# A change to a kernel

A Trainium2 kernel in raw Bass. Each change is traced through the code before it is run; then its result is given, and at the end why.

## The inputs

From the reference program:

~~~python
kernel_name = 'mk_flamingo_gated_d2_seqx_r8_e60e9b'
~~~

The reference program's inputs, by name, type and shape:

~~~text
x: float32 [16, 56, 128]
ctx_1024: float32 [16, 1500, 128]
mask_1x1xSxS2_ik0: int32 [1, 1, 56, 1500]
g_xattn: float32 [2]
g_ffn: float32 [2]
L0_xattn_Wq: float32 [128, 1024]
L0_xattn_bq: float32 [1024]
L0_xattn_Wk: float32 [128, 1024]
L0_xattn_bk: float32 [1024]
L0_xattn_Wv: float32 [128, 1024]
L0_xattn_bv: float32 [1024]
L0_xattn_Wo: float32 [1024, 128]
L0_xattn_bo: float32 [128]
L0_ffn_Wg: float32 [128, 8]
L0_ffn_W1: float32 [8, 128, 512]
L0_ffn_b1: float32 [8, 512]
L0_ffn_W2: float32 [8, 512, 128]
L0_ffn_b2: float32 [8, 128]
L1_xattn_w_q: float32 [128, 128]
L1_xattn_w_k: float32 [128, 128]
L1_xattn_w_v: float32 [128, 128]
L1_xattn_w_o: float32 [128, 128]
L1_ffn_Wr: float32 [8, 128]
L1_ffn_W1: float32 [8, 512, 128]
L1_ffn_W2: float32 [8, 128, 256]
~~~

## The kernel

This version passes the check below. Parts that the changes do not touch are left out, as marked.

~~~python
import concourse.bass as bass
from concourse import mybir
from contextlib import ExitStack
F32 = mybir.dt.float32
BF16 = mybir.dt.bfloat16
I32 = mybir.dt.int32
ALU = mybir.AluOpType
ACT = mybir.ActivationFunctionType
AX = mybir.AxisListType.X
P = 128
NB, NQ, C = 16, 56, 128
NK = 1500
KC, KP = 12, 125
H = 16
TOK = NB * NQ
HALF = TOK // 2
TILES = H * NQ // P
STEPS = NB * TILES
PAIR = 2 * TILES
BANKK = 500
DH0, DH1 = 64, 8
E = 8
FF0, FF1 = 512, 256
TOPK = TOK * 2 // E
EPS = 1e-5
T1 = H // 2
R1 = 2 * NQ
STEPS1 = NB * T1
W1T = 2 * DH1
VW = W1T + 1
KS_ROWS = 107
SHIFT_ROW = 96
KS_LOADS = 16 * 3 * T1
STACK = (0, 32, 64)
FIRST_ITEM = (0, 2, 4, 6, 7)
SECOND_ITEM = {0: 1, 1: 3, 2: 5, 4: 8}
MASK_ROWS = ((16, 0, 16), (48, 16, 16), (80, 32, 16), (99, 48, 8))
MASKED = -float(2 ** 100)
SHIFTS = [27, 23, 19, 15, 11, 7, 3, 0]
def least(eng, sem, value):
    if isinstance(value, int) and value <= 0:
        return
    eng.wait_ge(sem, value)
def apart(eng, done):
    eng.wait_ge(done, 1)
def first_loop_last(eng, count, body):
    body(0)
    with eng.Fori(1, count - 1) as i:
        body(i)
    body(count - 1)
def flamingo(nc, x, ctx_d, mask_d, g_xattn, g_ffn, Wq, bq, Wk, bk, Wv, bv, Wo, bo,
             Wg, W1, b1, W2, b2, w_q, w_k, w_v, w_o, Wr, V1, V2, out):
    stack = ExitStack()
    with stack:
        def sb(name, shape, dt=F32):
            return stack.enter_context(nc.sbuf_tensor(name, shape, dt))
        sems = {}
        def sem(name):
            if name not in sems:
                sems[name] = stack.enter_context(nc.semaphore(name))
            return sems[name]
        xT = sb("xT", [P, TOK])
        xn = sb("xn", [P, TOK])
        sq = sb("sq", [P, TOK])
# ... lines 65 to 80 left out
        tril = sb("tril", [P, E, E])
        rep = sb("repeat_ident", [NQ, HALF], BF16)
        keep = sb("keep", [NQ, 2])
        repk = sb("repeat_keep", [NQ, HALF], BF16)
        ones_q = sb("ones_q", [NQ, P], BF16)
        place_m = sb("place_mask_rows", [NQ, 112], BF16)
        parity_c = sb("parity_columns", [P, 2])
        parity_r = sb("parity_rows", [R1, W1T])
        merge = sb("merge_rows", [R1, NQ])
        tail = sb("tail_rows", [3, NK], BF16)
        mbias = sb("mask_bias", [NQ, NK], BF16)
        stage = sb("stage", [P, 2, FF0])
        wl1 = sb("L1_proj", [P, 4, C])
        wl1T = sb("L1_proj_T", [P, 4, C])
        woT = wl1T[:, 3, :]
        kvs = sb("kv_split", [P, 2, 2, C], BF16)
        bias_c = sb("bias_columns", [P, 64])
        U = sb("U", [P, H])
        qbias = sb("qbias", [P, H])
        prod = sb("bq_bk", [P, H])
        rrow = sq[0:H, :]
        rtile = sb("rtile", [STEPS, P])
        rcol = sb("rcol", [P, STEPS])
        crow = sb("crow", [H, 1])
        mx = sb("mx", [P, 4])
        mh = sb("minus_max_halves", [R1, 2, 2], BF16)
        on1 = sb("outputs_scaled1", [R1, T1 * W1T])
        identb = sb("ident_bf16", [P, P], BF16)
        nb = sb("nb", [P, 2])
        sums = sb("sums", [P, 2, 3])
        den = sb("den", [P, 2])
        gates = sb("gates", [P, 4])
        eps_c = sb("eps", [P, 1])
# ... lines 114 to 129 left out
        cols = sb("cols", [P, 8])
# ... lines 131 to 149 left out
        ks = qflat[:, 0:2 * T1 * NK].rearrange("p (a j n) -> p a j n", a=2, j=T1)
        kT = qflat[:, 2 * T1 * NK:2 * T1 * NK + 2 * NK].rearrange("p (a n) -> p a n", a=2)
        qs = W12[:, :, :, :].rearrange("p a b n -> p (a b n)")[:, 0:STEPS1 * R1]
        pt1 = pr32[0:KP, 0:2 * KC * R1].rearrange("p (a n) -> p a n", a=2)
        vals = [m[0:KP, :, :].rearrange("p a n -> p (a n)").bitcast(F32)[:, 0:KC * T1 * VW].rearrange(
            "p (c j w) -> p c j w", c=KC, j=T1) for m in (Ms, Ns)]
        wqs = stage[:, :, :].rearrange("p a n -> p (a n)").bitcast(BF16)[:, 0:2 * T1 * 112].rearrange(
            "p (a j m) -> p a j m", a=2, j=T1)
        aT = xn[:, :]
        mask_i = pr32[0:NQ, 0:NK].bitcast(I32)
        r_dram = nc.dram_tensor("r_rows", [NB, H, NQ], F32, kind="Internal").ap()
        ps = stack.enter_context(nc.psum_tensor("ps", [P, 8 * 512], F32))
        def bank(k, n=512, p=P):
            return ps[0:p, k * 512:k * 512 + n]
        block = stack.enter_context(nc.Block())
        def fold_part(dst, a, g):
            v = dst[:, a, :].rearrange("p (a c s n) -> p a c s n", a=2, s=2, n=C)
            return v[:, g % 4 // 2, :, g % 2, :]
        BQ, BK, BV, BO, OB = 0, 8, 16, 24, 25
        def blocks_of(name, n, width=P):
            return [raw[name][:, width * k:width * (k + 1)] for k in range(n)]
# ... lines 171 to 186 left out
        NG = len(groups)
        split_before = [sum(g[4] is not None for g in groups[:k]) for k in range(NG + 1)]
        def context_load(sp, b, parity, want):
            sp.dma_start(cx[:, parity, :], ctx_d[b].rearrange("(p c) d -> p (c d)", c=KC)).then_inc(sem("ld_cx"), 16)
        @block.sync
        def _(sp):
# ... lines 193 to 211 left out
            def pair(i):
                for m in range(2):
                    if not (isinstance(i, int) and i == 0 and m == 0):
                        sp.wait_ge(sem("a0_O"), PAIR * i + TILES * m)
                    context_load(sp, (2 * i + m + 1) % NB if isinstance(i, int) else 2 * i + (m + 1), (m + 1) % 2, 0)
# ... lines 217 to 219 left out
            sp.wait_ge(sem("a0_O"), STEPS)
            sp.dma_start(cx[:, 1, :], ctx_d[1].rearrange("(p c) d -> p (c d)", c=KC)).then_inc(sem("ldc1"), 16)
            sp.wait_ge(sem("x_2"), 2)
            sp.wait_ge(sem("mbias"), 1)
            for a in range(2):
                for r0, q0, nq in MASK_ROWS:
                    sp.dma_start(ks[r0:r0 + nq, a], mbias[q0:q0 + nq, :].unsqueeze(1).broadcast_to([nq, T1, NK])
                                 ).then_inc(sem(f"ks_fixed{a}"), 16)
                sp.dma_start(ks[SHIFT_ROW:SHIFT_ROW + 3, a], tail[:, :].unsqueeze(1).broadcast_to([3, T1, NK])
                             ).then_inc(sem(f"ks_fixed{a}"), 16)
            def stack_keys(parity):
                for r0, part in zip(STACK, (0, 0, 1)):
                    for j in range(T1):
                        sp.dma_start(ks[r0:r0 + W1T, parity, j, :], kT[W1T * j:W1T * (j + 1), part, :]
                                     ).then_inc(sem(f"ks{parity}"), 16)
            sp.wait_ge(sem("k0_lo"), 3)
            stack_keys(0)
            def pair1(i):
                for m in range(2):
                    b = 2 * i + m
                    if not (isinstance(i, int) and b >= NB - 2):
                        least(sp, sem("p_lo"), 6 * b - 3)
                        sp.dma_start(cx[:, m, :], ctx_d[2 * i + (m + 2)].rearrange("(p c) d -> p (c d)", c=KC)
                                     ).then_inc(sem(f"ldc{m}"), 16)
                    if not (isinstance(i, int) and b == NB - 1):
                        sp.wait_ge(sem("p_lo"), 12 * i + (6 * m + 6))
                        stack_keys(1 - m)
            first_loop_last(sp, NB // 2, pair1)
            sp.wait_ge(sem("out_rows"), 2)
            sp.dma_start(out.rearrange("b q c -> (b q) c").rearrange("(t p) c -> p t c", p=P),
                         xn[:, :].rearrange("p (t c) -> p t c", c=C)).then_inc(sem("stored"), 16)
            sp.wait_ge(sem("stored"), 16)
        @block.gpsimd
        def _(pool):
            chain = [0]
            def link(ins):
                chain[0] += 1
                ins.then_inc(sem("pool_chain"), 1)
                pool.wait_ge(sem("pool_chain"), chain[0])
            def small(dst, src, name="ld_small"):
                pool.dma_start(dst, src).then_inc(sem(name), 16)
# ... lines 261 to 273 left out
            pool.affine_select(out=ident[:, :], in_=ident[:, :], compare_op=ALU.not_equal, fill=1.0, base=0,
                               pattern=[[-1, P]], channel_multiplier=1).then_inc(sem("ident"), 1)
            pool.wait_ge(sem("ident"), 1)
            pool.tensor_copy(identb[:, :], ident[:, :])
            pool.memset(mean_w[:, :], 1.0 / C)
            pool.memset(eps_c[:, :], EPS)
            pool.memset(ones_c[:, :], 1.0)
            link(pool.memset(prod[:, :], 0.0))
            for t in (parity_c, parity_r, ones_q, tail):
                pool.memset(t[:, :], 1.0)
            pool.memset(merge[:, :], 0.0)
            pool.memset(place_m[:, :], 0.0)
            pool.memset(tril[:, :, :], 1.0)
            link(pool.memset(block1[:, :], 1.0))
            link(pool.memset(rep[:, :], 0.0))
            blk = block1[:, :].rearrange("p (b j) -> p b j", j=16)
            link(pool.affine_select(out=blk, in_=blk, compare_op=ALU.is_ge, fill=0.0, base=0,
                                    pattern=[[-16, 8], [0, 16]], channel_multiplier=1))
            link(pool.affine_select(out=blk, in_=blk, compare_op=ALU.is_ge, fill=0.0, base=15,
                                    pattern=[[16, 8], [0, 16]], channel_multiplier=-1))
            for r0 in STACK:
                v = parity_c[r0:r0 + W1T, 0:1]
                link(pool.affine_select(out=v, in_=v, compare_op=ALU.is_ge, fill=0.0, base=DH1 - 1,
                                        pattern=[[0, 1]], channel_multiplier=-1))
                v = parity_c[r0:r0 + W1T, 1:2]
                link(pool.affine_select(out=v, in_=v, compare_op=ALU.is_ge, fill=0.0, base=-DH1,
                                        pattern=[[0, 1]], channel_multiplier=1))
            for s_, v in enumerate((parity_r[:, 0:DH1], parity_r[:, DH1:W1T])):
                link(pool.affine_select(out=v, in_=v, compare_op=ALU.is_ge, fill=0.0, base=-NQ if s_ else NQ - 1,
                                        pattern=[[0, DH1]], channel_multiplier=1 if s_ else -1))
                link(pool.affine_select(out=merge[:, :], in_=merge[:, :], compare_op=ALU.not_equal, fill=1.0, base=-NQ * s_,
                                        pattern=[[-1, NQ]], channel_multiplier=1))
            for r0, q0, nq in MASK_ROWS:
                v = place_m[:, r0:r0 + nq]
                link(pool.affine_select(out=v, in_=v, compare_op=ALU.not_equal, fill=1.0, base=-q0,
                                        pattern=[[-1, nq]], channel_multiplier=1))
            link(pool.affine_select(out=tril[:, :, :], in_=tril[:, :, :], compare_op=ALU.is_ge, fill=0.0, base=-1,
                                    pattern=[[1, E], [-1, E]], channel_multiplier=0))
# ... lines 312 to 316 left out
            pool.memset(valid[:, 0:7], 1.0)
            pool.iota(pj[:, :], pattern=[[0, 16]], base=0, channel_multiplier=1).then_inc(sem("consts"), 1)
            pool.wait_ge(sem("folds0"), 8)
            def split_expert(e):
# ... lines 321 to 327 left out
                for k, ws in enumerate((W1s, W2s)):
                    pool.wait_ge(sem(f"ld_stage{k}"), 16 * (e + 1))
                    pool.tensor_copy(ws[:, 0, bass.ds(e * FF0, FF0)], stage[:, k, :]).then_inc(sem("w_hi"), 1)
                    pool.wait_ge(sem("w_hi"), 2 * e + (k + 1))
                    pool.tensor_tensor(ws[:, 1, bass.ds(e * FF0, FF0)], stage[:, k, :],
                                       ws[:, 0, bass.ds(e * FF0, FF0)], ALU.subtract).then_inc(sem("w_lo"), 1)
            first_loop_last(pool, E, split_expert)
            pool.wait_ge(sem("prep_a"), NG)
# ... lines 336 to 347 left out
                def lows(e):
                    for k in range(units):
                        pool.wait_ge(sem(f"f{L}_hi"), units * e + (k + 1))
                        pool.tensor_tensor(hid_s[:, 1, k % 4, :], hid[:, k % 4, :], hid_s[:, 0, k % 4, :],
                                           ALU.subtract).then_inc(sem(f"f{L}_lo"), 1)
                first_loop_last(pool, E, lows)
        def head_view(a, h, half):
            v = qo[:, a, :].rearrange("c (b h q) -> c b h q", h=H, q=NQ)
            return v[:, 8 * half:8 * half + 8, h, :]
        def three(pe, dst, w, m, start=True, stop=True):
            pe.matmul(dst, w(0), m(0), start=start, stop=False, skip_group_check=True)
            pe.matmul(dst, w(0), m(1), start=False, stop=False, skip_group_check=True)
            return pe.matmul(dst, w(1), m(0), start=False, stop=stop, skip_group_check=True)
        def pe_norm(pe, k):
            for h in range(2):
                if k:
                    pe.wait_ge(sem(f"x_{k}"), h + 1)
                pe.matmul(bank(h, HALF), mean_w[:, :], xT[:, HALF * h:HALF * (h + 1)],
                          start=True, stop=True).then_inc(sem("n_mean"), 1)
            for h in range(2):
                pe.wait_ge(sem("n_sq"), 2 * k + h + 1)
                pe.matmul(bank(2 + h, HALF), mean_w[:, :], sq[:, HALF * h:HALF * (h + 1)],
                          start=True, stop=True).then_inc(sem("n_var"), 1)
        def pe_fold_queries(pe, L):
            pe.wait_ge(sem("n_lo"), 2)
            pe.wait_ge(sem("M0"), 4)
            def two_heads(i):
                for k in range(4):
                    h, half = 2 * i + k // 2, k % 2
                    least(pe, sem(f"q{L}_lo"), 4 * i + (k - 3))
                    three(pe, bank(4 + k, HALF), lambda a: Ms[:, a, bass.ds(h * C, C)],
                          lambda a: xn_s[:, a, HALF * half:HALF * (half + 1)]).then_inc(sem(f"q{L}"), 1)
            first_loop_last(pe, H // 2, two_heads)
        def scores_bank(pe, L, s, n, j):
            parity = (n // TILES) % 2
            for k, (a, b) in enumerate(((0, 0), (0, 1), (1, 0))):
                last = pe.matmul(bank(j, BANKK), qo[:, a, bass.ds(s * P, P)], cT[:, parity, b, BANKK * j:BANKK * (j + 1)],
                                 start=k == 0, stop=k == 2)
            last.then_inc(sem(f"a{L}_S"), 1)
# ... lines 387 to 430 left out
        def pe_attention(pe, L):
            pe.wait_ge(sem(f"q{L}_lo"), 2 * H)
            for j in range(3):
                scores_bank(pe, L, 0, 0, j)
            def pair(i):
                for n in range(PAIR):
                    pe_step(pe, L, i, n)
            first_loop_last(pe, NB // 2, pair)
            pe.wait_ge(sem(f"a{L}_on"), STEPS)
            pe.transpose(bank(6 + (STEPS - 1) % 2)[:, 384:512], o_n[:, (STEPS - 1) % 2, :], ident[:, :]
                         ).then_inc(sem(f"a{L}_OT"), 1)
        def keys_mm(pe, dst, parity, g):
            return three(pe, dst, lambda a: kvs[:, a, 0, :], lambda a: cT[:, parity, a, BANKK * g:BANKK * (g + 1)])
        def values_mm(pe, dst, parity, g):
            for c in range(4):
                k = 4 * g + c
                last = three(pe, dst[0:KP, C * c:C * (c + 1)], lambda a: cT[:, parity, a, KP * k:KP * (k + 1)],
                             lambda a: kvs[:, a, 1, :])
            return last
        def pe_stack_queries(pe):
            pe.wait_ge(sem("n_lo"), 6)
            def two_tiles(i):
                for k in range(4):
                    j, half = 2 * i + k // 2, k % 2
                    least(pe, sem("qs_lo"), 4 * i + (k - 3))
                    dst = bank(4 + k, HALF, KS_ROWS)
                    three(pe, dst, lambda a: wqs[:, a, j, 0:KS_ROWS] if isinstance(j, int) else
                          wqs[:, a].rearrange("p j m -> p (j m)")[:, bass.ds(j * 112, KS_ROWS)],
                          lambda a: xn_s[:, a, HALF * half:HALF * (half + 1)], stop=False)
                    pe.matmul(dst, place_m[:, 0:KS_ROWS], rep[:, :], start=False, stop=True, skip_group_check=True
                              ).then_inc(sem("qs_mm"), 1)
            first_loop_last(pe, T1 // 2, two_tiles)
        def tile_scores(pe, tau, n):
            j, parity = n % T1, n // T1 % 2
            for g in range(3):
                last = pe.matmul(bank(g, BANKK, R1), qs[0:KS_ROWS, bass.ds(tau * R1, R1)],
                                 ks[0:KS_ROWS, parity, j, BANKK * g:BANKK * (g + 1)], start=True, stop=True)
                if g:
                    last.then_inc(sem("b_Sq"), 1)
        def ahead(i, n, d):
            return not (isinstance(i, int) and 2 * T1 * i + n + d >= STEPS1)
        def prepares(i, n):
            return not (isinstance(i, int) and 2 * i + n // T1 == NB - 1)
        def next_item(pe, i, n, k):
            b = 2 * i + n // T1
            par = 1 - n // T1
            if k == 0:
                least(pe, sem("p_hi"), 9 * b)
                pe.wait_ge(sem(f"ldc{par}"), 16 * i + 16)
            elif k <= 6:
                pe.wait_ge(sem("p_lo"), 6 * b + k)
# ... lines 482 to 484 left out
                least(pe, sem("om_done"), b)
# ... lines 486 to 494 left out
        def pe_step1(pe, i, n):
# ... lines 496 to 498 left out
            if ahead(i, n, 2):
                pe.wait_ge(sem("b_m"), tau + 2)
                if j == T1 - 2:
                    pe.wait_ge(sem(f"ks{1 - n // T1}"), KS_LOADS * (i + n // T1) + KS_LOADS)
                tile_scores(pe, tau + 2, (n + 2) % (2 * T1))
            for g in range(3):
                least(pe, sem("b_E"), 3 * tau + (g - 2))
                if g == 0:
                    pe.wait_ge(sem("b_sh"), tau + 1)
                if g == 2 and ahead(i, n, 1):
                    shift(pe, tau + 1, n + 1)
# ... lines 510 to 519 left out
                next_item(pe, i, n, SECOND_ITEM[j])
            if j == 3 and not (isinstance(b, int) and b == 0):
                if prep:
                    pe.wait_ge(sem("p_hi"), 9 * b + 7)
                else:
                    pe.wait_ge(sem("p_hi"), 9 * (NB - 1))
                merge_outputs(pe, b)
        def shift(pe, tau, n):
            pe.wait_ge(sem("b_h"), tau + 1)
            pe.transpose(bank(5)[0:2, 4 * R1:4 * R1 + R1 // 2].bitcast(BF16), mh[:, n % 2, :], identb[0:R1, 0:R1]
                         ).then_inc(sem("b_shT"), 1)
        def outputs(pe, i, n):
            tau = 2 * T1 * i + n
            t = (n - 1) % (2 * T1)
            j, par = t % T1, t // T1
            pe.wait_ge(sem("b_E"), 3 * tau)
            if j == 0:
                least(pe, sem("on_done"), 2 * i + n // T1)
            for k in range(KC):
                last = pe.matmul(bank(6)[0:R1, VW * j:VW * (j + 1)], pt1[:, t % 2, R1 * k:R1 * (k + 1)],
                                 vals[par][:, k, j, :], start=k == 0, stop=k == KC - 1)
            last.then_inc(sem("b_O"), 1)
        def merge_outputs(pe, b):
            pe.wait_ge(sem("on_done"), b)
            pe.matmul(bank(7, NQ), on1[:, :], merge[:, :], start=True, stop=True).then_inc(sem("om_mm"), 1)
        def pe_attention1(pe):
            pe.wait_ge(sem("qs_lo"), 2 * T1)
            pe.wait_ge(sem("v_ones"), 1)
            for a in range(2):
                pe.wait_ge(sem(f"ks_fixed{a}"), 80)
            pe.wait_ge(sem("ks0"), KS_LOADS)
            tile_scores(pe, 0, 0)
            pe.wait_ge(sem("b_m"), 1)
            tile_scores(pe, 1, 1)
            shift(pe, 0, 0)
            def pair(i):
                for n in range(2 * T1):
                    pe_step1(pe, i, n)
            first_loop_last(pe, NB // 2, pair)
            outputs(pe, NB // 2, 0)
            pe.wait_ge(sem("om_done"), NB - 1)
            merge_outputs(pe, NB)
        def pe_project(pe, L):
            pe.wait_ge(sem(f"a{L}_olo"), STEPS)
            pe.wait_ge(sem("N0"), 4)
            for half in range(2):
                for h in range(H):
                    last = three(pe, bank(4 + half, HALF).rearrange("p (b q) -> p b q", q=NQ), lambda a: Ns[:, a, h * C:(h + 1) * C],
                                 lambda a: head_view(a, h, half), start=h == 0, stop=h == H - 1)
                last.then_inc(sem(f"proj{L}"), 1)
        def pe_experts(pe, L):
# ... lines 571 to 585 left out
            def expert(e):
                for k in range(units):
# ... lines 588 to 597 left out
                    if L == 0 and k == 4:
                        pe.wait_ge(sem("tk_flag"), e + 1)
                        pe.matmul(bank(0, 1), block1[:, :], flag[:, 0:1], start=True, stop=True).then_inc(sem("tk_sum"), 1)
            if L == 0:
                pe.wait_ge(sem("w_lo"), 2 * E)
# ... lines 603 to 679 left out
            pe.wait_ge(sem("om_done"), NB)
# ... lines 681 to 699 left out
        def act_norm(act, k):
            for h in range(2):
                act.wait_ge(sem("n_var"), 2 * k + h + 1)
                act.activation(sq[:, HALF * h:HALF * (h + 1)], bank(2 + h, HALF), ACT.Sqrt, bias=eps_c[:, :]
                               ).then_inc(sem("n_sd"), 1)
            for h in range(2):
                act.wait_ge(sem("n_xn"), 2 * k + h + 1)
                act.activation(xn_s[:, 0, HALF * h:HALF * (h + 1)], xn[:, HALF * h:HALF * (h + 1)], ACT.Copy
                               ).then_inc(sem("n_hi"), 1)
        def act_fold_queries(act, L):
            def two_heads(i):
                for k in range(4):
                    h, half = 2 * i + k // 2, k % 2
                    act.wait_ge(sem(f"q{L}"), 4 * i + (k + 1))
                    apart(act, sem("prep"))
                    act.activation(head_view(0, h, half) if isinstance(h, int) else dyn_head(0, h, half),
                                   bank(4 + k, HALF).rearrange("p (b q) -> p b q", q=NQ),
                                   ACT.Identity, bias=qbias[:, bass.ds(h, 1)]).then_inc(sem(f"q{L}_hi"), 1)
            first_loop_last(act, H // 2, two_heads)
        def dyn_head(a, h, half):
            v = qo[:, a, :].rearrange("c (b n) -> c b n", n=H * NQ)
            return v[:, 8 * half:8 * half + 8, bass.ds(h * NQ, NQ)]
        def act_exp(act, L, s, n):
            act.wait_ge(sem(f"a{L}_nb"), s + 1)
            for j in range(3):
                act.activation(pr[:, n % 2, BANKK * j:BANKK * (j + 1)], bank(j, BANKK), ACT.Exp, bias=nb[:, n % 2:n % 2 + 1],
                               accum_out=sums[:, n % 2, j:j + 1]).then_inc(sem(f"a{L}_E"), 1)
        def context_share(L, i, n):
            t = n % TILES
            if not 2 <= t <= 5 or (L == 1 and isinstance(i, int) and i == NB // 2 - 1 and n >= TILES):
                return None
            return 1 - (n // TILES) % 2, 3 * KP * (t - 2)
        def act_out_hi(act, L, i, n):
            s = PAIR * i + n
            act.wait_ge(sem(f"a{L}_OT"), s)
            b = bank(6 + (n + 1) % 2)
            share = context_share(L, i, n)
            if share:
                act.activation(cT[:, share[0], 0, share[1]:share[1] + 3 * KP], b[:, 0:3 * KP], ACT.Copy)
            else:
                apart(act, sem("prep"))
            act.activation(qo[:, 0, bass.ds(s * P - P, P)], b[:, 384:512], ACT.Copy).then_inc(sem(f"a{L}_ohi"), 1)
# ... lines 742 to 761 left out
        def qs_part(r0, r1, j, half, s_):
            v = qs[r0:r1].rearrange("p (b n) -> p b n", n=T1 * R1)
            return v[:, 8 * half:8 * half + 8, bass.ds(j * R1 + s_ * NQ, NQ)]
        def act_values(act, parity, g, k, done):
            act.activation(vals[parity][:, 4 * g:4 * g + 4, :, 0:W1T],
                           bank(k)[0:KP, :].rearrange("p (c j d) -> p c j d", c=4, j=T1), ACT.Copy).then_inc(sem(done), 1)
        def act_experts(act, L):
            units = 8 if L == 0 else 4
            def hidden(e, v):
                k, de = v % units, v // units
                f, half = k // 2, k % 2
                act.wait_ge(sem(f"f{L}_up"), units * e + (v + 1))
                if L == 0:
                    act.activation(hid[:, k % 4, :], bank(2 + k % 4, HALF), ACT.Gelu,
                                   bias=b1_now[:, 4 * de + f:4 * de + f + 1]).then_inc(sem("f0_h"), 1)
                else:
                    least(act, sem("f1_h"), 4 * e + (v - 1))
                    act.activation(sel_silu(k % 2), bank(4 + k % 2, HALF), ACT.Silu).then_inc(sem("f1_silu"), 1)
            def biases(e):
                act.wait_ge(sem("b1_now"), e + 1)
# ... lines 782 to 802 left out
        def sel_silu(k):
            return sq[:, HALF * k:HALF * (k + 1)]
        def half_of(t, h):
            return t[:, HALF * h:HALF * (h + 1)]
        @block.scalar
        def _(act):
            for k, (load, srcs, rows, f32, split, col) in enumerate(groups):
# ... lines 810 to 816 left out
                else:
                    act.activation(split[:, 0, col:col + n], src, ACT.Copy).then_inc(sem("prep_a"), 1)
            for g in range(8):
                act.wait_ge(sem("fold_mm"), g + 1)
# ... lines 821 to 839 left out
            for g in range(3):
                act.wait_ge(sem("k0_mm"), g + 1)
                act.activation(kT[:, 0, BANKK * g:BANKK * (g + 1)], bank(g, BANKK), ACT.Copy).then_inc(sem("k0_hi"), 1)
            for g in range(3):
                act.wait_ge(sem("v0_mm"), g + 1)
                act_values(act, 0, g, 3 + g, "v0_out")
            act_norm(act, 2)
            def two_tiles(i):
                for k in range(4):
                    j, half = 2 * i + k // 2, k % 2
                    act.wait_ge(sem("qs_mm"), 4 * i + (k + 1))
                    apart(act, sem("prep"))
                    for s_ in range(2):
                        last = act.activation(qs_part(0, KS_ROWS, j, half, s_),
                                              bank(4 + k, HALF, KS_ROWS).rearrange("p (b q) -> p b q", q=NQ),
                                              ACT.Copy, scale=parity_c[0:KS_ROWS, s_:s_ + 1])
                    last.then_inc(sem("qs_hi"), 1)
            first_loop_last(act, T1 // 2, two_tiles)
            act.wait_ge(sem("b_shT"), 1)
            act.activation(qs[SHIFT_ROW:SHIFT_ROW + 2, 0:R1], shift_rows, ACT.Copy).then_inc(sem("b_sh"), 1)
            def item(i, n, k):
                b = 2 * i + n // T1
                act.wait_ge(sem("p_mm"), 9 * b + (k + 1))
                if k < 3:
                    act.activation(cT[:, 0, 0, BANKK * k:BANKK * (k + 1)], bank(7, BANKK), ACT.Copy).then_inc(sem("p_hi"), 1)
                elif k < 6:
                    act.activation(kT[:, 0, BANKK * (k - 3):BANKK * (k - 2)], bank(7, BANKK), ACT.Copy).then_inc(sem("p_hi"), 1)
                else:
                    act_values(act, 1 - n // T1, k - 6, 7, "p_hi")
            def pair1(i):
                for n in range(2 * T1):
                    tau, j = 2 * T1 * i + n, n % T1
                    if (j - 1) in SECOND_ITEM and prepares(i, n):
                        item(i, n, SECOND_ITEM[j - 1])
                    for g in range(3):
                        act.wait_ge(sem("b_St"), 3 * tau + (g + 1))
                        act.activation(pt1[:, n % 2, 4 * R1 * g:4 * R1 * (g + 1)], bank(3 + g)[0:KP, 0:4 * R1], ACT.Exp
                                       ).then_inc(sem("b_E"), 1)
                    if ahead(i, n, 1):
                        act.wait_ge(sem("b_shT"), tau + 2)
                        apart(act, sem("prep"))
                        act.activation(qs[SHIFT_ROW:SHIFT_ROW + 2, bass.ds(tau * R1 + R1, R1)], shift_rows, ACT.Copy
                                       ).then_inc(sem("b_sh"), 1)
                    if prepares(i, n) and j < 5:
                        item(i, n, FIRST_ITEM[j])
            first_loop_last(act, NB // 2, pair1)
            act_norm(act, 3)
            act.wait_ge(sem("lg_rel"), 1)
            act.activation(half_of(acc, 0)[:, 0:56], half_of(tmp, 0)[:, 64:120], ACT.Exp).then_inc(sem("lg_exp"), 1)
            act_experts(act, 1)
        @block.vector
        def _(dve):
            chain = [0]
            def link(ins):
                chain[0] += 1
                ins.then_inc(sem("dve_chain"), 1)
                dve.wait_ge(sem("dve_chain"), chain[0])
            def minus(dst, src, hi, scale=None):
                if scale is None:
                    return dve.tensor_tensor(dst, src, hi, ALU.subtract)
                return dve.scalar_tensor_tensor(dst, src, scale, hi, ALU.mult, ALU.subtract)
            def norm(k):
                for h in range(2):
                    dve.wait_ge(sem("n_mean"), 2 * k + h + 1)
                    link(dve.tensor_tensor(half_of(xn, h), half_of(xT, h), bank(h, HALF), ALU.subtract))
                    dve.tensor_tensor(half_of(sq, h), half_of(xn, h), half_of(xn, h), ALU.mult).then_inc(sem("n_sq"), 1)
                for h in range(2):
                    dve.wait_ge(sem("n_sd"), 2 * k + h + 1)
                    link(dve.reciprocal(half_of(sq, h), half_of(sq, h)))
                    if k == 2:
                        link(dve.tensor_tensor(half_of(xn, h), half_of(xn, h), half_of(sq, h), ALU.mult))
                        dve.wait_ge(sem("keep_mm"), 1)
                        dve.tensor_tensor(half_of(xn, h), half_of(xn, h), bank(6, HALF), ALU.mult).then_inc(sem("n_xn"), 1)
                    else:
                        dve.tensor_tensor(half_of(xn, h), half_of(xn, h), half_of(sq, h), ALU.mult).then_inc(sem("n_xn"), 1)
                for h in range(2):
                    dve.wait_ge(sem("n_hi"), 2 * k + h + 1)
                    minus(half_of(xn_s[:, 1, :], h), half_of(xn, h), half_of(xn_s[:, 0, :], h)).then_inc(sem("n_lo"), 1)
            def fold_queries(L):
                def two_heads(i):
                    for k in range(4):
                        h, half = 2 * i + k // 2, k % 2
                        dve.wait_ge(sem(f"q{L}_hi"), 4 * i + (k + 1))
                        dve.scalar_tensor_tensor(dyn_head(1, h, half), bank(4 + k, HALF).rearrange("p (b q) -> p b q", q=NQ),
                                                 qbias[:, bass.ds(h, 1)], dyn_head(0, h, half), ALU.add, ALU.subtract
                                                 ).then_inc(sem(f"q{L}_lo"), 1)
                first_loop_last(dve, H // 2, two_heads)
            def maxima(L, s, n, part):
                if part == 0:
                    dve.wait_ge(sem(f"a{L}_S"), 3 * s + 2)
# ... lines 930 to 945 left out
            def out_lo(L, i, n):
                s = PAIR * i + n
                dve.wait_ge(sem(f"a{L}_ohi"), s)
                b = bank(6 + (n + 1) % 2)
                share = context_share(L, i, n)
                if share:
                    cols_ = slice(share[1], share[1] + 3 * KP)
                    minus(cT[:, share[0], 1, cols_], b[:, 0:3 * KP], cT[:, share[0], 0, cols_]).then_inc(sem(f"cT{L}"), 1)
                minus(qo[:, 1, bass.ds(s * P - P, P)], b[:, 384:512], qo[:, 0, bass.ds(s * P - P, P)]).then_inc(sem(f"a{L}_olo"), 1)
# ... lines 955 to 977 left out
            def residual(L, k):
                for h in range(2):
                    dve.wait_ge(sem(f"proj{L}"), h + 1)
                    if L == 0:
                        link(dve.tensor_scalar(half_of(sq, h), bank(4 + h, HALF), bias_c[:, OB:OB + 1], gates[:, 0:1],
                                               ALU.add, ALU.mult))
                    else:
                        link(dve.tensor_scalar(half_of(sq, h), bank(4 + h, HALF), gates[:, 1:2], None, ALU.mult))
                    dve.tensor_tensor(half_of(xT, h), half_of(xT, h), half_of(sq, h), ALU.add).then_inc(sem(f"x_{k}"), 1)
            def experts(L, round_of=None):
                units = 8 if L == 0 else 4
                def high(e, v):
                    k, de = v % units, v // units
                    if L == 1:
                        dve.wait_ge(sem("f1_silu"), 4 * e + (v + 1))
                        least(dve, sem("f1_lo"), 4 * e + (v - 3))
                        dve.tensor_tensor(hid[:, k % 4, :], bank(2 + k % 2, HALF), sel_silu(k % 2), ALU.mult
                                          ).then_inc(sem("f1_h"), 1)
                    dve.wait_ge(sem(f"f{L}_h"), units * e + (v + 1))
                    least(dve, sem(f"f{L}_Y"), units * e + (v - 3))
                    dve.tensor_copy(hid_s[:, 0, k % 4, :], hid[:, k % 4, :]).then_inc(sem(f"f{L}_hi"), 1)
                def biases(e):
                    dve.wait_ge(sem("f0_h"), 8 * e + 2)
                    dve.tensor_scalar(b1_now[:, :], b1c[:, bass.ds(4 * e, 8)], 0.0, None, ALU.add).then_inc(sem("b1_now"), 1)
                def expert(e):
                    if L == 0 and not (isinstance(e, int) and e == 0):
                        biases(e)
                    for k in range(units):
                        if not (isinstance(e, int) and e == E - 1 and k >= units - 2):
                            high(e, k + 2)
                        if round_of:
                            round_of(e, k)
# ... lines 1010 to 1070 left out
            SC = DH0 ** -0.5
# ... lines 1072 to 1081 left out
            link(dve.tensor_scalar(prefix[:, :], jsh[:, 0:1], 0, None, ALU.bitwise_and))
            dve.tensor_copy(Wg_rep[:, :, :], wg_raw[:, :].unsqueeze(2).broadcast_to([P, E, 16])).then_inc(sem("bias_cols"), 1)
            dve.wait_ge(sem("N0"), 4)
            dve.wait_ge(sem("M0"), 4)
# ... lines 1086 to 1112 left out
            dve.tensor_scalar(mbias[:, :].rearrange("q (c p) -> q c p", p=KP), mask_i.rearrange("q (p c) -> q c p", c=KC),
                              0.0, MASKED, ALU.is_equal, ALU.mult).then_inc(sem("mbias"), 1)
            dve.wait_ge(sem("mbias"), 1)
            link(dve.reduce_max(keep[:, 0:1], mbias[:, :], AX))
            link(dve.tensor_scalar(keep[:, 1:2], keep[:, 0:1], 0.0, None, ALU.is_ge))
            dve.tensor_scalar(repk[:, :], rep[:, :], keep[:, 1:2], None, ALU.mult).then_inc(sem("repk"), 1)
            for a in range(2):
                last = dve.memset(vals[a][:, :, :, W1T:VW], 1.0)
            last.then_inc(sem("v_ones"), 1)
            for g in range(3):
                dve.wait_ge(sem("k0_hi"), g + 1)
                c_ = slice(BANKK * g, BANKK * (g + 1))
                minus(kT[:, 1, c_], bank(g, BANKK), kT[:, 0, c_]).then_inc(sem("k0_lo"), 1)
            norm(2)
            def two_tiles(i):
                for k in range(4):
                    j, half = 2 * i + k // 2, k % 2
                    dve.wait_ge(sem("qs_hi"), 4 * i + (k + 1))
                    lo = slice(STACK[1], STACK[1] + W1T)
                    for s_ in range(2):
                        dst = qs_part(lo.start, lo.stop, j, half, s_)
                        last = dve.scalar_tensor_tensor(dst, bank(4 + k, HALF)[lo].rearrange("p (b q) -> p b q", q=NQ),
                                                        parity_c[lo, s_:s_ + 1], dst, ALU.mult, ALU.subtract)
                    last.then_inc(sem("qs_lo"), 1)
            first_loop_last(dve, T1 // 2, two_tiles)
            def maxima1(tau, n):
                dve.wait_ge(sem("b_Sq"), 2 * tau + 1)
                dve.tensor_reduce(mx[0:R1, 0:1], ps[0:R1, 0:1024].rearrange("p (j k) -> p j k", k=512)[:, :, 0:BANKK],
                                  mybir.AxisListType.XY, ALU.max)
                dve.wait_ge(sem("b_Sq"), 2 * tau + 2)
                dve.reduce_max(mx[0:R1, 1:2], bank(2, BANKK, R1), AX).then_inc(sem("b_m"), 1)
                dve.wait_ge(sem("b_m"), tau + 1)
                dve.tensor_scalar(mx[0:R1, 2:3], mx[0:R1, 0:1], mx[0:R1, 1:2], -1.0, ALU.max, ALU.mult).then_inc(sem("b_c"), 1)
                dve.wait_ge(sem("b_c"), 2 * tau + 1)
                dve.tensor_copy(mh[:, n % 2, 0:1], mx[0:R1, 2:3]).then_inc(sem("b_c"), 1)
                dve.wait_ge(sem("b_c"), 2 * tau + 2)
                dve.tensor_tensor(mh[:, n % 2, 1:2], mx[0:R1, 2:3], mh[:, n % 2, 0:1], ALU.subtract).then_inc(sem("b_h"), 1)
            def item(i, n, k):
                b = 2 * i + n // T1
                dve.wait_ge(sem("p_hi"), 9 * b + (k + 1))
                c_ = slice(BANKK * (k % 3), BANKK * (k % 3 + 1))
                hi, lo = (cT[:, 0, 0, c_], cT[:, 0, 1, c_]) if k < 3 else (kT[:, 0, c_], kT[:, 1, c_])
                minus(lo, bank(7, BANKK), hi).then_inc(sem("p_lo"), 1)
            def scale_outputs(b):
                dve.wait_ge(sem("b_O"), T1 * b)
                o = bank(6)[0:R1, 0:T1 * VW].rearrange("p (j w) -> p j w", w=VW)
                o1 = on1[:, :].rearrange("p (j w) -> p j w", w=W1T)
                dve.reciprocal(cols[0:R1, :].unsqueeze(2), o[:, :, W1T:VW]).then_inc(sem("on_r"), 1)
                dve.wait_ge(sem("on_r"), 2 * b - 1)
                dve.tensor_tensor(o1, o[:, :, 0:W1T], cols[0:R1, :].unsqueeze(2).broadcast_to([R1, T1, W1T]), ALU.mult
                                  ).then_inc(sem("on_r"), 1)
                dve.wait_ge(sem("on_r"), 2 * b)
                dve.tensor_tensor(o1, o1, parity_r[:, :].unsqueeze(1).broadcast_to([R1, T1, W1T]), ALU.mult
                                  ).then_inc(sem("on_done"), 1)
            def keep_outputs(b):
                dve.wait_ge(sem("om_mm"), b)
                dve.tensor_scalar(aT[:, bass.ds(NQ * b - NQ, NQ)], bank(7, NQ), 0.0, None, ALU.add).then_inc(sem("om_done"), 1)
            maxima1(0, 0)
            maxima1(1, 1)
            def pair1(i):
                for n in range(2 * T1):
                    tau, j, b = 2 * T1 * i + n, n % T1, 2 * i + n // T1
                    if 1 <= j < 4 and prepares(i, n):
                        item(i, n, SECOND_ITEM[j - 1])
                    if j == 1 and not (isinstance(b, int) and b == 0):
                        scale_outputs(b)
                    if j == 4 and not (isinstance(b, int) and b == 0):
                        keep_outputs(b)
                    if ahead(i, n, 2):
                        maxima1(tau + 2, n)
                    if prepares(i, n) and j < 3:
                        item(i, n, FIRST_ITEM[j])
            first_loop_last(dve, NB // 2, pair1)
            scale_outputs(NB)
            keep_outputs(NB)
            residual(1, 3)
            norm(3)
            T7 = 7
            lg = tmp[:, 0:56]
            rel = tmp[:, 64:120]
            ex = acc[:, 0:56]
# ... lines 1194 to 1208 left out
            link(dve.tensor_reduce(top, v3(lg), AX, ALU.max))
            dve.tensor_tensor(v3(rel), v3(lg), top.unsqueeze(2).broadcast_to([P, T7, E]), ALU.subtract).then_inc(sem("lg_rel"), 1)
            dve.wait_ge(sem("lg_exp"), 1)
            link(dve.tensor_tensor(ex, ex, rank, ALU.mult))
            link(dve.tensor_reduce(top, v3(ex), AX, ALU.add))
            link(dve.reciprocal(top, top))
            dve.tensor_tensor(v3(lg), v3(ex), top.unsqueeze(2).broadcast_to([P, T7, E]), ALU.mult).then_inc(sem("rw"), 1)
            dve.wait_ge(sem("rw_T"), 1)
            link(dve.tensor_copy(sel[0:E, 0:512], bank(0)[0:E, :]))
# ... lines 1218 to 1224 left out
_INS = ['x', 'ctx_1024', 'mask_1x1xSxS2_ik0', 'g_xattn', 'g_ffn', 'L0_xattn_Wq', 'L0_xattn_bq', 'L0_xattn_Wk',
# ... lines 1226 to 1228 left out
def kernel(**inputs):
# ... lines 1230 to 1235 left out
    for name in _INS:
        a = _np.ascontiguousarray(inputs[name])
        arrays[f"in_{name}_dram"] = a
        args.append(nc.dram_tensor(f"in_{name}_dram", a.shape, _mybir.dt.from_np(a.dtype), kind="ExternalInput").ap())
    args.append(nc.dram_tensor("out_0_dram", (NB, NQ, C), F32, kind="ExternalOutput").ap())
# ... lines 1241 to 1244 left out
~~~

## The check

Each version is built for the chip and then run in the instruction-level simulator with its race detector on. The run must end, and the outputs must be finite and agree with the reference within bounds. A version can fail by a data race, a semaphore race, a deadlock, NaN or inf, wrong values, a read of memory that it has not written, or a refusal by the build. The simulator fills memory that was never written with NaN and refuses most reads of bytes that still belong to an earlier tile. The race detector takes semaphore waits and drains, with what follows from them, as order. Queue order serves between TensorE's matmuls and transposes, except in the row-tile case below; on another engine it does not order a compute instruction's write after an earlier compute instruction's read, whatever the distance. It also counts as data races, when nothing orders them, two engines on one PSUM bank and 32-partition quadrant, reads included; two matmuls from different row tiles of one tiling mode into one bank and quadrant; and two Pool instructions in which different Q7 cores both read or both write the same 16 partitions, the cores being counted from each operand's start partition. A wait on an engine's compute instruction covers its earlier compute instructions. Most reads of SBUF or PSUM bytes last written under another tensor's name are refused, padding included.

## Change 1, to the kernel above

~~~diff
--- before.py
+++ after.py
@@ -30,7 +30,7 @@
 VW = W1T + 1
 KS_ROWS = 107
 SHIFT_ROW = 96
-KS_LOADS = 16 * 3 * T1
+KS_LOADS = 16 * 3
 STACK = (0, 32, 64)
 FIRST_ITEM = (0, 2, 4, 6, 7)
 SECOND_ITEM = {0: 1, 1: 3, 2: 5, 4: 8}
@@ -85,10 +85,12 @@
         ones_q = sb("ones_q", [NQ, P], BF16)
         place_m = sb("place_mask_rows", [NQ, 112], BF16)
         parity_c = sb("parity_columns", [P, 2])
-        parity_r = sb("parity_rows", [R1, W1T])
-        merge = sb("merge_rows", [R1, NQ])
-        tail = sb("tail_rows", [3, NK], BF16)
-        mbias = sb("mask_bias", [NQ, NK], BF16)
+        pick = sb("pick", [P, 2, 2, 192])
+        o1 = sq[:, 0:4 * R1].rearrange("p (a g n) -> p a g n", a=2, g=2)
+        rsum = sq[:, 4 * R1:4 * R1 + NQ]
+        mask_ones = sb("mask_bias_and_ones", [67, NK], BF16)
+        mbias = mask_ones[0:NQ]
+        tail = mask_ones[64:67]
         stage = sb("stage", [P, 2, FF0])
         wl1 = sb("L1_proj", [P, 4, C])
         wl1T = sb("L1_proj_T", [P, 4, C])
@@ -104,7 +106,6 @@
         crow = sb("crow", [H, 1])
         mx = sb("mx", [P, 4])
         mh = sb("minus_max_halves", [R1, 2, 2], BF16)
-        on1 = sb("outputs_scaled1", [R1, T1 * W1T])
         identb = sb("ident_bf16", [P, P], BF16)
         nb = sb("nb", [P, 2])
         sums = sb("sums", [P, 2, 3])
@@ -229,9 +230,8 @@
                              ).then_inc(sem(f"ks_fixed{a}"), 16)
             def stack_keys(parity):
                 for r0, part in zip(STACK, (0, 0, 1)):
-                    for j in range(T1):
-                        sp.dma_start(ks[r0:r0 + W1T, parity, j, :], kT[W1T * j:W1T * (j + 1), part, :]
-                                     ).then_inc(sem(f"ks{parity}"), 16)
+                    sp.dma_start(ks[r0:r0 + W1T, parity, :, :], kT[:, part, :].rearrange("(j d) n -> d j n", d=W1T)
+                                 ).then_inc(sem(f"ks{parity}"), 16)
             sp.wait_ge(sem("k0_lo"), 3)
             stack_keys(0)
             def pair1(i):
@@ -279,9 +279,9 @@
             pool.memset(eps_c[:, :], EPS)
             pool.memset(ones_c[:, :], 1.0)
             link(pool.memset(prod[:, :], 0.0))
-            for t in (parity_c, parity_r, ones_q, tail):
+            for t in (parity_c, ones_q, tail):
                 pool.memset(t[:, :], 1.0)
-            pool.memset(merge[:, :], 0.0)
+            pool.memset(pick[:, :, :, :], 0.0)
             pool.memset(place_m[:, :], 0.0)
             pool.memset(tril[:, :, :], 1.0)
             link(pool.memset(block1[:, :], 1.0))
@@ -298,11 +298,11 @@
                 v = parity_c[r0:r0 + W1T, 1:2]
                 link(pool.affine_select(out=v, in_=v, compare_op=ALU.is_ge, fill=0.0, base=-DH1,
                                         pattern=[[0, 1]], channel_multiplier=1))
-            for s_, v in enumerate((parity_r[:, 0:DH1], parity_r[:, DH1:W1T])):
-                link(pool.affine_select(out=v, in_=v, compare_op=ALU.is_ge, fill=0.0, base=-NQ if s_ else NQ - 1,
-                                        pattern=[[0, DH1]], channel_multiplier=1 if s_ else -1))
-                link(pool.affine_select(out=merge[:, :], in_=merge[:, :], compare_op=ALU.not_equal, fill=1.0, base=-NQ * s_,
-                                        pattern=[[-1, NQ]], channel_multiplier=1))
+            for s_ in range(2):
+                for kind in range(2):
+                    v = pick[:, kind, s_, 64:128].rearrange("p (j x) -> p j x", x=W1T)[:, :, DH1 * s_:DH1 * (s_ + 1)]
+                    link(pool.affine_select(out=v, in_=v, compare_op=ALU.not_equal, fill=1.0, base=-W1T if kind else -DH1 * s_,
+                                            pattern=[[-32, 4], [0 if kind else -1, DH1]], channel_multiplier=1))
             for r0, q0, nq in MASK_ROWS:
                 v = place_m[:, r0:r0 + nq]
                 link(pool.affine_select(out=v, in_=v, compare_op=ALU.not_equal, fill=1.0, base=-q0,
@@ -523,7 +523,7 @@
                     pe.wait_ge(sem("p_hi"), 9 * b + 7)
                 else:
                     pe.wait_ge(sem("p_hi"), 9 * (NB - 1))
-                merge_outputs(pe, b)
+                merge_outputs(pe, b, 1 - n // T1)
         def shift(pe, tau, n):
             pe.wait_ge(sem("b_h"), tau + 1)
             pe.transpose(bank(5)[0:2, 4 * R1:4 * R1 + R1 // 2].bitcast(BF16), mh[:, n % 2, :], identb[0:R1, 0:R1]
@@ -533,15 +533,19 @@
             t = (n - 1) % (2 * T1)
             j, par = t % T1, t // T1
             pe.wait_ge(sem("b_E"), 3 * tau)
-            if j == 0:
-                least(pe, sem("on_done"), 2 * i + n // T1)
+            least(pe, sem("b_ev"), tau - 1)
             for k in range(KC):
-                last = pe.matmul(bank(6)[0:R1, VW * j:VW * (j + 1)], pt1[:, t % 2, R1 * k:R1 * (k + 1)],
-                                 vals[par][:, k, j, :], start=k == 0, stop=k == KC - 1)
+                last = pe.matmul(bank(6, R1, VW), vals[par][:, k, j, :], pt1[:, t % 2, R1 * k:R1 * (k + 1)],
+                                 start=k == 0, stop=k == KC - 1)
             last.then_inc(sem("b_O"), 1)
-        def merge_outputs(pe, b):
-            pe.wait_ge(sem("on_done"), b)
-            pe.matmul(bank(7, NQ), on1[:, :], merge[:, :], start=True, stop=True).then_inc(sem("om_mm"), 1)
+        def merge_outputs(pe, b, par):
+            pe.wait_ge(sem("b_ev"), T1 * b)
+            for kind in range(2):
+                for g in range(2):
+                    for s_ in range(2):
+                        last = pe.matmul(bank(7)[:, 64 * kind:64 * kind + NQ], pick[:, kind, s_, 64 * (1 - g):64 * (1 - g) + P],
+                                         o1[:, par, g, NQ * s_:NQ * (s_ + 1)], start=g + s_ == 0, stop=g + s_ == 2)
+            last.then_inc(sem("om_mm"), 1)
         def pe_attention1(pe):
             pe.wait_ge(sem("qs_lo"), 2 * T1)
             pe.wait_ge(sem("v_ones"), 1)
@@ -558,7 +562,7 @@
             first_loop_last(pe, NB // 2, pair)
             outputs(pe, NB // 2, 0)
             pe.wait_ge(sem("om_done"), NB - 1)
-            merge_outputs(pe, NB)
+            merge_outputs(pe, NB, 1)
         def pe_project(pe, L):
             pe.wait_ge(sem(f"a{L}_olo"), STEPS)
             pe.wait_ge(sem("N0"), 4)
@@ -866,9 +870,18 @@
                     act.activation(kT[:, 0, BANKK * (k - 3):BANKK * (k - 2)], bank(7, BANKK), ACT.Copy).then_inc(sem("p_hi"), 1)
                 else:
                     act_values(act, 1 - n // T1, k - 6, 7, "p_hi")
+            def keep_outputs(tau, n):
+                j, par = n % T1, n // T1 % 2
+                if isinstance(tau, int) and tau == 0:
+                    act.wait_ge(sem("o1_zero"), 1)
+                act.wait_ge(sem("b_O"), tau + 1)
+                act.activation(o1[32 * (j % 4):32 * (j % 4) + VW, par, j // 4, :], bank(6, R1, VW), ACT.Copy
+                               ).then_inc(sem("b_ev"), 1)
             def pair1(i):
                 for n in range(2 * T1):
                     tau, j = 2 * T1 * i + n, n % T1
+                    if not (isinstance(tau, int) and tau < 2):
+                        keep_outputs(tau - 2, (n - 2) % (2 * T1))
                     if (j - 1) in SECOND_ITEM and prepares(i, n):
                         item(i, n, SECOND_ITEM[j - 1])
                     for g in range(3):
@@ -883,6 +896,8 @@
                     if prepares(i, n) and j < 5:
                         item(i, n, FIRST_ITEM[j])
             first_loop_last(act, NB // 2, pair1)
+            for tau in (STEPS1 - 2, STEPS1 - 1):
+                keep_outputs(tau, tau % (2 * T1))
             act_norm(act, 3)
             act.wait_ge(sem("lg_rel"), 1)
             act.activation(half_of(acc, 0)[:, 0:56], half_of(tmp, 0)[:, 64:120], ACT.Exp).then_inc(sem("lg_exp"), 1)
@@ -1124,6 +1139,7 @@
                 c_ = slice(BANKK * g, BANKK * (g + 1))
                 minus(kT[:, 1, c_], bank(g, BANKK), kT[:, 0, c_]).then_inc(sem("k0_lo"), 1)
             norm(2)
+            dve.memset(sq[:, 0:4 * R1], 0.0).then_inc(sem("o1_zero"), 1)
             def two_tiles(i):
                 for k in range(4):
                     j, half = 2 * i + k // 2, k % 2
@@ -1154,19 +1170,10 @@
                 hi, lo = (cT[:, 0, 0, c_], cT[:, 0, 1, c_]) if k < 3 else (kT[:, 0, c_], kT[:, 1, c_])
                 minus(lo, bank(7, BANKK), hi).then_inc(sem("p_lo"), 1)
             def scale_outputs(b):
-                dve.wait_ge(sem("b_O"), T1 * b)
-                o = bank(6)[0:R1, 0:T1 * VW].rearrange("p (j w) -> p j w", w=VW)
-                o1 = on1[:, :].rearrange("p (j w) -> p j w", w=W1T)
-                dve.reciprocal(cols[0:R1, :].unsqueeze(2), o[:, :, W1T:VW]).then_inc(sem("on_r"), 1)
-                dve.wait_ge(sem("on_r"), 2 * b - 1)
-                dve.tensor_tensor(o1, o[:, :, 0:W1T], cols[0:R1, :].unsqueeze(2).broadcast_to([R1, T1, W1T]), ALU.mult
-                                  ).then_inc(sem("on_r"), 1)
-                dve.wait_ge(sem("on_r"), 2 * b)
-                dve.tensor_tensor(o1, o1, parity_r[:, :].unsqueeze(1).broadcast_to([R1, T1, W1T]), ALU.mult
-                                  ).then_inc(sem("on_done"), 1)
-            def keep_outputs(b):
                 dve.wait_ge(sem("om_mm"), b)
-                dve.tensor_scalar(aT[:, bass.ds(NQ * b - NQ, NQ)], bank(7, NQ), 0.0, None, ALU.add).then_inc(sem("om_done"), 1)
+                dve.reciprocal(rsum[:, :], bank(7)[:, 64:64 + NQ]).then_inc(sem("rsum"), 1)
+                dve.wait_ge(sem("rsum"), b)
+                dve.tensor_tensor(aT[:, bass.ds(NQ * b - NQ, NQ)], bank(7, NQ), rsum[:, :], ALU.mult).then_inc(sem("om_done"), 1)
             maxima1(0, 0)
             maxima1(1, 1)
             def pair1(i):
@@ -1174,17 +1181,14 @@
                     tau, j, b = 2 * T1 * i + n, n % T1, 2 * i + n // T1
                     if 1 <= j < 4 and prepares(i, n):
                         item(i, n, SECOND_ITEM[j - 1])
-                    if j == 1 and not (isinstance(b, int) and b == 0):
+                    if j == 4 and not (isinstance(b, int) and b == 0):
                         scale_outputs(b)
-                    if j == 4 and not (isinstance(b, int) and b == 0):
-                        keep_outputs(b)
                     if ahead(i, n, 2):
                         maxima1(tau + 2, n)
                     if prepares(i, n) and j < 3:
                         item(i, n, FIRST_ITEM[j])
             first_loop_last(dve, NB // 2, pair1)
             scale_outputs(NB)
-            keep_outputs(NB)
             residual(1, 3)
             norm(3)
             T7 = 7
~~~

### Trace

1. The diff in order, without judgement.
- `KS_LOADS` goes from 384 to 48.
- `parity_r`, `merge` and `on1` go. `pick` [128,2,2,192] arrives. `o1` and `rsum` become views of `sq`. `mbias` and `tail` become partitions 0:56 and 64:67 of `mask_ones`.
- `stack_keys` issues one DMA per stack row group, with source `kT[:, part, :].rearrange("(j d) n -> d j n", d=W1T)`.
- Pool fills `pick` with a memset and four selects.
- `outputs` swaps its operands and writes `bank(6, R1, VW)`. `merge_outputs` issues eight matmuls into bank 7.
- ACT gains `keep_outputs` (`b_O` to `b_ev`).
- DVE gains a memset of `sq` (`o1_zero`), and `scale_outputs` now works on bank 7 (`om_mm`, `rsum`, `om_done`).

2. Space. `pick` takes 2·2·192·4 = 3072 bytes per partition. `parity_r` (64), `merge` (224), `on1` (512) and one of the two 3000-byte mask rows leave, 3800 in all. The total shrinks.

3. `mask_ones`. Pool writes rows 64:67 with `memset(t[:, :], 1.0)` and DVE writes rows 0:56. The DMA sources stay inside those rows, and rows 56:64 have no printed reader. Both writes and reads use the same tensor name.

4. Is `pick` right? In kind 0 the fill lands where p = 32j + x + 8s, at column 64 + 16j + 8s + x. In kind 1 it lands at p = 32j + 16. For g=0 the window 64:192 gives outputs 0..63 from the filled columns and zeros for the rest. For g=1 the window 0:128 gives outputs 64..127. Row 16 of each 32-row group is the sum row, since `VW` is 17. The unlinked memset precedes `link(pool.memset(block1...))`, whose wait covers it before the selects. The mapping is correct.

5. Is `o1` initialised on the rows the merge contracts? ACT writes 17 of every 32 rows. Rows 17..31 come from `dve.memset(sq[:, 0:4 * R1], 0.0)`, which covers 448 columns. The earlier DVE reads of `sq` in `norm(2)` end with `n_xn`; ACT waits on that and raises `n_hi`, on which DVE waits before the memset. ACT's first write waits on `o1_zero`. No NaN enters the merge.

6. The bank 6 cycle.
- At tau=1 PE waits `b_E` ≥ 3, `least(..., 0)` is skipped, and `b_O` becomes 1.
- At ACT step 2, `keep_outputs(0, 0)` waits `b_O` ≥ 1 and raises `b_ev` to 1. PE at tau=2 asks for `b_ev` ≥ 1.
- At tau=50 PE needs `b_ev` ≥ 49. ACT gives it by evicting tile 48 at its step 50, which needs `b_O` ≥ 49 from PE step 49.
- At the tail PE's `outputs(pe, NB // 2, 0)` has tau=128 and asks for 127. ACT evicts 126, then 127 after `b_O` = 128. `merge_outputs(pe, NB, 1)` then waits 128.

The cycle does not close on itself in the printed lines, and PE's write is never beside ACT's read of bank 6.

7. Parity and reuse of `o1`. At item b, step j=3, PE waits `b_ev` ≥ 8b, so tiles up to 8b-1 are present. Argument `1 - n // T1` is the parity of item b-1. ACT rewrites that half from tile 8(b+1) on, after a `b_O` that PE raises later than the merge. The Trainium skill's TensorE page says matmuls complete in program order, so that increment covers the merge's reads.

8. Merge in bank 7. Each kind has start at g+s=0 and stop at g+s=2. The second kind's start clears bits, not the finished sums in columns 0:56, as the skill's page "PSUM — Partial Sum Buffer" says. DVE waits `om_mm` ≥ b for the last matmul. The reciprocal raises `rsum`, and the multiply waits for it. Its two inputs are one PSUM operand and one SBUF operand, which is legal.

9. Does the next reciprocal overwrite `rsum` too early? The printed `least(pe, sem("om_done"), b)` in `next_item`, and the final `om_done` wait of NB-1, stand on PE before later merges. The exact item of the former is left out (`next_item`), so it is not guessed at. The final `residual` writes `sq` only after `proj1`, behind the printed `pe.wait_ge(sem("om_done"), NB)`.

10. ACT's new access. `o1[32 * (j % 4):..., par, j // 4, :]` starts at partition 0, 32, 64 or 96 and has 17 rows. The input is bank 6, rows 0:17, 112 columns. Both are fp32 and both memories are open to ScalarE.

11. Counts of the key DMAs. Three DMAs raise `ks0` or `ks1` by 48, and PE asks for `KS_LOADS * (i + n // T1) + KS_LOADS`. For i=0, n=6 that is `ks1` ≥ 48; for i=0, n=14 it is `ks0` ≥ 96. Both match the issued loads.

12. What does each key DMA read? The passing form used `kT[W1T * j:W1T * (j + 1), part, :]`, one 16-partition block per DMA. The new source has dimensions d (16, one partition each), j (8, sixteen partitions each) and n (1500). The destination's j steps 1500 elements inside a row, which is ordinary. The source's j steps whole partitions in a non-leading dimension.

13. The skill's page "DMA: Bandwidth & Descriptors" says an SBUF-side pattern of this kind takes its partition from dim 0 only and applies later steps inside that partition's row. Its exemption is for a destination walked through a shape register; this is a source. The SP queue issues it, and that page gives no different rule for SP.

14. Size of the step. `kT` is a slice of `qflat` ending at element 2·8·1500 + 2·1500 = 27000, so the row is at least 27000 elements, 54000 bytes if bf16. For j=1 the step is 16 rows, at least 864000 bytes along one partition. That is beyond the 224 KiB partition. Only j=0 reads its intended keys; j=1..7 leave the tensor and the memory behind it.

15. Can another reading save it? A simulator that treats the pattern as flat partition·row + element indexing would fetch partitions 16j+d, exactly the intended keys, and every other part traced above holds. No printed line settles which addressing applies, so some chance of a pass remains. A builder refusal is possible too, but the page describes the form as building.

16. Forecast. Output transposition, eviction, zeroing and merging close. The riskiest access is the single key DMA, first issued by `stack_keys(0)` before any layer-1 score and independent of schedule. Under the chip's addressing rule it reads out of bounds from j=1 on, so an out-of-bounds access is the expected first failure. Wrong keys or a refusal of the pattern rank behind it.

Verdict before the run: it reads memory that it has not written, or goes out of bounds (chance of passing: 40 in 100).

### Result

The version was refused by the build.

~~~text
AssertionError: Cannot rearrange SBTensorHandle or PSumTensorHandle across different partitions
  line 1245, in kernel: flamingo(nc, *args)
  line 192, in flamingo: @block.sync
  line 236, in _: stack_keys(0)
  line 233, in stack_keys: sp.dma_start(ks[r0:r0 + W1T, parity, :, :], kT[:, part, :].rearrange("(j d) n -> d j n", d=W1T)
~~~

## Trying a fix

Steps 12 to 14 found this access and step 16 ranked its refusal. The message refuses `kT[:, part, :].rearrange("(j d) n -> d j n", d=W1T)` in `stack_keys(0)`. One DMA per 16-partition block cures it, with `KS_LOADS` counting all 24.

~~~diff
--- before.py
+++ after.py
@@ -31,5 +31,5 @@
 KS_ROWS = 107
 SHIFT_ROW = 96
-KS_LOADS = 16 * 3
+KS_LOADS = 16 * 3 * T1
 STACK = (0, 32, 64)
 FIRST_ITEM = (0, 2, 4, 6, 7)
@@ -231,6 +231,7 @@
             def stack_keys(parity):
                 for r0, part in zip(STACK, (0, 0, 1)):
-                    sp.dma_start(ks[r0:r0 + W1T, parity, :, :], kT[:, part, :].rearrange("(j d) n -> d j n", d=W1T)
-                                 ).then_inc(sem(f"ks{parity}"), 16)
+                    for j in range(T1):
+                        sp.dma_start(ks[r0:r0 + W1T, parity, j, :], kT[W1T * j:W1T * (j + 1), part, :]
+                                     ).then_inc(sem(f"ks{parity}"), 16)
             sp.wait_ge(sem("k0_lo"), 3)
             stack_keys(0)
~~~

Each source now stays on 16 consecutive partitions, and each stacking raises its semaphore by 24 · 16 = 384, the value PE waits for. The transposed outputs, `o1`, `pick` and the merge remain. The refusal came while the sync block was built, so the later blocks are untried; an ordering fault between `b_O`, `b_ev` and `om_done`, or a left-out reader of `sq`, is the main remaining risk. The printed waits close, so a pass is likely. Chance of passing: 84 in 100.

The patched version failed with a data race.

~~~text
RaceCondition: Serialization hazard (Pool instruction with Q7 core 4 writing SBUF partitions 64-79 then Pool instruction with Q7 core 0 writing SBUF partitions 64-79): the earlier instruction is Pool instruction #25 and engine Pool is only synchronized with Pool instructions through #24 when the current instruction issues; two Q7 cores both reading, or both writing, the same 16 SBUF partitions at the same time can corrupt data and hang the Pool engine (seen on trn2 hardware). Make the Pool engine wait for the earlier instruction's completion before it issues the current one.
Earlier instruction:
I-344 :  PL Memset wait:S[pool_chain]>=3 out=[dt.float32@parity_columns_set:[[2, 128], [1, 2]]] mode=Const constant=1065353216 
Current instruction:
I-346 :  PL Memset out=[dt.bfloat16@mask_bias_and_ones_set+96000:[[1500, 3], [1, 1500]]] mode=Const constant=16256 
~~~

### A second try, on top of the first

The build refusal is gone and a fault that it hid now shows. `tail` is now `mask_ones[64:67]`. Cores are counted from the operand's start partition, so its memset, offset 96000 in the message, writes partitions 64-66 with core 0. The memset of `parity_c`, #25, writes 64-79 with core 4, and the last wait covers only #24. The memset of `pick`, which follows, is the same slip on the other side. The line `tail = mask_ones[64:67]` set it off. A repair needs a completed wait before and after that memset. Between `link(pool.memset(block1...))` and `link(pool.memset(rep...))` both waits already stand; `rep` has 56 partitions and cannot meet it. Moving it there leaves the counts of `pool_chain` unchanged.

~~~diff
--- before.py
+++ after.py
@@ -281,5 +281,5 @@
             pool.memset(ones_c[:, :], 1.0)
             link(pool.memset(prod[:, :], 0.0))
-            for t in (parity_c, ones_q, tail):
+            for t in (parity_c, ones_q):
                 pool.memset(t[:, :], 1.0)
             pool.memset(pick[:, :, :, :], 0.0)
@@ -287,4 +287,5 @@
             pool.memset(tril[:, :, :], 1.0)
             link(pool.memset(block1[:, :], 1.0))
+            pool.memset(tail[:, :], 1.0)
             link(pool.memset(rep[:, :], 0.0))
             blk = block1[:, :].rearrange("p (b j) -> p b j", j=16)
~~~

The wait on `block1` completes every earlier Pool memset before `tail` is written, and the wait on `rep` completes `tail` before the first select. The only unlinked neighbour is `rep`, on partitions 0-55, so no 16-partition block is shared. No semaphore count moves. The run stopped early in Pool's setup, so the attention loop is still untested; an ordering fault there or in a left-out line remains possible, but the printed waits close. Chance of passing: 83 in 100.

The patched version passed the check.

The run confirms that per-block sources build and that the moved memset of `tail` clears the Pool race; the patched version was not run on a chip. Both hunks cure their faults without an added wait. Given up is the single key DMA per row group: each stacking issues 24 again instead of 3. The transposed outputs and the merge through `pick` stay. Waits on both sides of the memset's old place would also serve. The second try's "needs a completed wait before and after" is too strong: a `tail` that starts at partition 0 needs neither. The pass tests the hunks together.

## Why change 1 failed

`kT` is a view of the on-chip tensor `qflat` with 128 partitions in dim 0, and the rearrange moves a part of that dimension behind another. The builder asserts on this while tracing, before any instruction is simulated. The rule comes from the message; the Trainium skill's SBUF page gives the ground, that an operand's partitions come from dim 0 alone. Before change 1 each source was a plain slice of 16 partitions.

The second fault falls under the check's rule on two Pool instructions in which different Q7 cores write the same 16 partitions. Before change 1 `tail` was a tensor of its own that started at partition 0, so its core 0 wrote partitions that core 0 also wrote in the neighbouring memsets.

On a chip. The build refuses this version, so no program exists and nothing reaches a chip.

The trace in hindsight. Steps 12 and 13 found the right line and the right property, but step 14 turned it into an access out of bounds, and steps 15 and 16 ranked a refusal behind that. They took the skill's "Builds and runs" for such patterns as covering this builder's `rearrange`, which refuses before a pattern exists. The printed on-chip rearranges all keep `p`, `q` or `c` whole in front, and both splits of rows, on `out` and `ctx_d`, are of DRAM tensors. That contrast gave a refusal more weight than step 16 allowed.

Step 3 closed `tail` too soon: it compared rows and tensor names but did not count the cores from partition 64. Step 15's claim that every other part traced holds falls with it, as the first try's run showed. The memsets of `tril` and `block1` stood in the same conflict as those of `parity_c` and `pick`, for the link on `block1` waits only after that memset has been issued. The patched version separates all four from `tail` by the wait that `block1` already had, and the wait on `rep` keeps `tail` apart from the selects.

To carry over. When several per-block DMAs from an SBUF tensor are merged into one, check whether the rearrange splits the partition dimension, since this builder refuses that outright; the same split on a DRAM tensor is allowed. When an operand of a Pool compute instruction moves to another start partition, recount the cores against every Pool instruction that no completed wait separates from it, reads against reads and writes against writes.
